# A change to a kernel

A Trainium2 kernel in raw Bass. Each change is traced through the code before it is run; then its result is given, and at the end why.

## The inputs

From the reference program:

~~~python
kernel_name = 'mk_seq_preln_d1_jaxref_r4_5c7816'
_drawn_inputs = setup_inputs
def setup_inputs(seed: int=0):
    np.random.seed(seed)
    _w = jnp.asarray
    def _L0_attn_setup():
        import jax, jax.numpy as jnp
        import numpy as np
        B, S, H = (2, 512, 512)
        NH, HD = (16, H // 16)
        WINDOW = 256
        THETA = 10000.0
        EPS = 1e-06
        def rmsnorm(x, w):
            var = jnp.mean(jnp.square(x), axis=-1, keepdims=True)
            return x * jax.lax.rsqrt(var + EPS) * w
        def rope(x, cos, sin):
            d2 = x.shape[-1] // 2
            x1, x2 = (x[..., :d2], x[..., d2:])
            c = cos[None, :, None, :]
            s = sin[None, :, None, :]
            return jnp.concatenate([x1 * c - x2 * s, x2 * c + x1 * s], axis=-1)
        key = jax.random.key(seed)
        k1, k2, k3 = jax.random.split(key, 3)
        sc = 1.0 / np.sqrt(H)
        return {'hidden_states': jax.random.normal(k1, (B, S, H), dtype=jnp.float32), 'Wqkv': jax.random.normal(k2, (H, 3 * H), dtype=jnp.float32) * sc, 'q_norm_w': jnp.ones((H,), dtype=jnp.float32), 'k_norm_w': jnp.ones((H,), dtype=jnp.float32), 'Wo': jax.random.normal(k3, (H, H), dtype=jnp.float32) * sc}
    _L0_attn_in = _L0_attn_setup()
    def _L0_ffn_setup():
        import jax, jax.numpy as jnp
        import numpy as np
        def ternary_quantize(t, threshold, scale):
            return jnp.where(t > threshold, scale, jnp.where(t < -threshold, -scale, 0.0)).astype(t.dtype)
        key = jax.random.key(seed)
        k1, k2, k3 = jax.random.split(key, 3)
        B, S, D = (4, 1024, 512)
        x = jax.random.normal(k1, (B, S, D), dtype=jnp.float32)
        weight = jax.random.normal(k2, (D, D), dtype=jnp.float32) * 0.02
        rram_variation = jax.random.normal(k3, (D, D), dtype=jnp.float32) * 0.05
        return {'x': x, 'weight': weight, 'rram_variation': rram_variation}
    _L0_ffn_in = _L0_ffn_setup()
    _d = {'L0_attn_hidden_states': _L0_attn_in['hidden_states'], 'L0_attn_Wqkv': _L0_attn_in['Wqkv'], 'L0_attn_q_norm_w': _L0_attn_in['q_norm_w'], 'L0_attn_k_norm_w': _L0_attn_in['k_norm_w'], 'L0_attn_Wo': _L0_attn_in['Wo'], 'L0_ffn_weight': _L0_ffn_in['weight'], 'L0_ffn_rram_variation': _L0_ffn_in['rram_variation']}
    _x0 = _d['L0_attn_hidden_states']
    _d['L0_attn_hidden_states'] = jax.random.normal(jax.random.fold_in(jax.random.key(seed), 1), (1, 2048, 512), dtype=_x0.dtype)
    del _x0
    return _d
def setup_inputs(seed=0):
    import zlib
    import numpy as np
    out = dict(_drawn_inputs(seed))
    spreads = {'L0_attn_q_norm_w': (1.0, 0.2), 'L0_attn_k_norm_w': (1.0, 0.2)}
    factors = {}
    for name, (base, spread) in spreads.items():
        noise = np.random.default_rng([zlib.crc32(name.encode()), seed]).standard_normal(out[name].shape)
        drawn = base * np.exp(spread * noise) if base else spread * noise
        out[name] = jnp.asarray(drawn.astype(out[name].dtype))
    for name, factor in factors.items():
        out[name] = (out[name] * factor).astype(out[name].dtype)
    return out
~~~

## The kernel

This version passes the check below. Parts that the changes do not touch are left out, as marked.

~~~python
from contextlib import ExitStack
import numpy as np
import concourse.bass as bass
from concourse import mybir
F32 = mybir.dt.float32
F32R = mybir.dt.float32r
BF16 = mybir.dt.bfloat16
U32 = mybir.dt.uint32
ALU = mybir.AluOpType
ACT = mybir.ActivationFunctionType
AX_X = mybir.AxisListType.X
P = 128
SEQ, DIM = 2048, 512
# ... lines 14 to 16 left out
TILES = SEQ // P
CHUNKS = DIM // P
GROUP = 512
GT = GROUP // P
GROUPS = SEQ // GROUP
# ... lines 22 to 33 left out
def build(nc, x_d, wqkv_d, qkw_d, wo_d, wf_d, rram_d, cos_d, sin_d, ident_d, out_d):
    ctx = ExitStack()
    with ctx:
        def sb(name, shape, dt=F32):
            return ctx.enter_context(nc.sbuf_tensor(name, shape, dt))
        def steps(name):
            return ctx.enter_context(nc.semaphore(name))
# ... lines 41 to 45 left out
        wqk = region_w[:, 0:8192].rearrange("p (s k n) -> p s k n", s=2, k=CHUNKS)
# ... lines 47 to 52 left out
        x_t = [region_t[:, 4096 * i:4096 * (i + 1)].rearrange("p (s k t) -> p s k t", s=2, k=CHUNKS)
# ... lines 54 to 56 left out
        region_o = sb("region_o", [P, 8192])
# ... lines 58 to 72 left out
        normed = sb("normed", [P, 4, GROUP])
        o_stage = normed[:, 2:4, :]
        out_stage = normed
        half_h = sb("half_h", [P, 4, GROUP], F32R)
# ... lines 77 to 109 left out
        psum = ctx.enter_context(nc.psum_tensor("psum", [P, 8, 512], F32))
        BANK_XT, BANK_LAST_XT, BANK_PAIR, BANK_RMS = 0, 1, 2, 6
        BANK_ST, BANK_O = 4, 7
        BANK_WO, BANK_XQ, BANK_FFN = 0, 7, 5
# ... lines 114 to 125 left out
        w_high, w_low, first_low = steps("w_high"), steps("w_low"), steps("first_low")
        bn, aggr, ln_dev, ln_rstd, xhat = (steps(n) for n in ("bn", "aggr", "ln_dev", "ln_rstd", "xhat"))
        xtr, xt_high, xt_low = steps("xtr"), steps("xt_high"), steps("xt_low")
        qk_mm, v_mm, v_out = steps("qk_mm"), steps("v_mm"), steps("v_out")
        roped, squared, rotated, sq_added = steps("roped"), steps("squared"), steps("rotated"), steps("sq_added")
# ... lines 131 to 158 left out
        def f32(ap):
            return ap.bitcast(F32)
# ... lines 161 to 163 left out
        def pair_bank(g, p):
            return BANK_PAIR + 2 * (BLOCKS.index((g, p)) % 2)
# ... lines 166 to 175 left out
        def v_bank(t):
            g, i = divmod(t, GT)
            return pair_bank(g, 4 + i // 2) + i % 2 if (g, 4 + i // 2) in BLOCKS else BANK_ST + (t + 1) % 2
# ... lines 179 to 182 left out
        def w_halves(p):
            for half in range(2):
                yield (qk_raw(p)[:, :, P * half:P * (half + 1)],
                       lambda s, half=half: wqk[:, s, :, 256 * p + P * half:256 * p + P * (half + 1)])
# ... lines 187 to 208 left out
        def half_from(h):
            return SEQ - GROUP if h == 0 else SEQ // 2
# ... lines 211 to 215 left out
        TERN_OPS = {t + 2 * i: (k, i) for k, t in enumerate(TERN) for i in range(4)}
# ... lines 217 to 222 left out
        after = {2 * c + half: 32 * c + 29 + PV_LAG + 6 * half for c in range(CHUNKS) for half in range(2)}
        after[2 * CHUNKS - 1] += 4
        LOAD_SUMS = {n + 3 - u % 2: u for u, n in after.items()}
        SLACK = [4, 4, 2, 0]
        RECIP = {n + 5 - u % 2 + SLACK[u // 2]: u for u, n in after.items()}
        STORE_RECS = {n + 6 - u % 2 + SLACK[u // 2]: u for u, n in after.items()}
        SPREAD = {n + 8 - u % 2 + SLACK[u // 2]: u for u, n in after.items()}
        DIVIDE = {n + 11 - u % 2 + 2 * q + 2 * SLACK[u // 2]: 2 * u + q for u, n in after.items() for q in range(2)}
        LAST_UNITS, STAGED_LAST = 2 * CHUNKS - 2, 4 * (2 * HEADS - 1) + 5 + PV_LAG
        EARLY_O = [STEPS - 3, STEPS + 1, STEPS + 5]
        SPLIT_O = [(g, c) for g in range(3) for c in range(CHUNKS - 1)] + [(g, CHUNKS - 1) for g in range(3)] + [
            (3, c) for c in range(CHUNKS)]
        BY_DVE = (0, CHUNKS - 1)
        LATE_SCALE = {1: 2, 2: 3, 3: 6, 4: 7}
        FILL_O = {STEPS + 2 * i: (2 + i % 2, [i // 2]) for i in range(5)}
        LATE_STORES = {6: 2, 12: 3, 18: 6, 22: 7}
        LAST = STEPS + 32
        WO_S = [16, 20, 24, 28]
        block = ctx.enter_context(nc.Block())
        @block.sync
        def _(eng):
            def load_x(g):
                for i in range(GT):
                    if g:
                        eng.wait_ge(xhat, GT * (g - 1) + i + 1)
# ... lines 248 to 253 stand in the diff
                eng.dma_start(stage_w[:, k % 2, 0:DIM], wo_d[P * k:P * (k + 1), :]).then_inc(a_wraw[k % 2], 16)
            def load_trig(g):
                cols = slice(GROUP * g, GROUP * (g + 1))
                eng.dma_start(trig[:, g % 2, 0, :], cos_d[:, cols]).then_inc(a_trig[g % 2], 16)
                eng.dma_start(trig[:, g % 2, 1, :], sin_d[:, cols]).then_inc(a_trig[g % 2], 16)
            def store_half(g, c):
                n = 8 * g + c
                qk, hg, half = c // 4, (c // 2) % 2, c % 2
                eng.wait_ge(q_high, place(n) + 1)
                low_wait(eng, n)
                stored = a_half if n < 8 * GROUPS - 4 else a_last
                for s, kept in enumerate((high_buffer(n), low_buffer(n))):
                    dst = qk_scr[qk, 8 * hg:8 * hg + 8, s, HALF * half:HALF * (half + 1), GROUP * g:GROUP * (g + 1)]
                    eng.dma_start(dst.rearrange("h d t -> d h t"), f32(kept)).then_inc(stored[n % 4], 16)
            w_rows = wqkv_d.rearrange("(k p) n -> p k n", p=P)
# ... lines 269 to 277 stand in the diff
            load_wqk(3)
            eng.dma_start(v_raw, w_rows[:, :, 2 * DIM:3 * DIM]).then_inc(a_wv, 16)
            eng.wait_ge(const_set, 4)
            eng.dma_start(ones_scr.rearrange("r (b t) -> (r b) t", t=P), ones[0:TILES, :]).then_inc(a_one, 16)
            for g in range(GROUPS):
                if g == 1:
                    eng.wait_ge(wv_low, CHUNKS)
                    for k in range(2):
                        load_wo(k)
                if g + 1 < GROUPS:
                    if 16 * (g - 1) + 15 >= 0:
                        eng.wait_ge(roped, 16 * (g - 1) + 16)
                    load_trig(g + 1)
                if g:
                    for c in range(4, 8 if g + 1 < GROUPS else 6):
                        store_half(g - 1, c)
                if g + 2 < GROUPS:
                    load_x(g + 2)
                if g + 1 < GROUPS:
                    for c in range(4):
                        store_half(g, c)
            def prepare_stack(i):
                eng.wait_ge(a_one, 16)
                if i < 2:
                    eng.wait_ge(qk_mm, 8 * GROUPS)
# ... lines 303 to 305 left out
            def load_columns(h, cols, landed):
                i = h % NSTACK
                for qk, stack, single, both in ((0, q_stack, 0, HEAD_DIM), (1, k_stack, 2 * HEAD_DIM, 0)):
                    eng.dma_start(f32(stack[i][single:single + HEAD_DIM, cols]), qk_scr[qk, h, 0, :, cols]).then_inc(landed, 16)
                    eng.dma_start(f32(stack[i][both:both + 2 * HEAD_DIM, cols]),
                                  qk_scr[qk, h].rearrange("s d t -> (s d) t")[:, cols]).then_inc(landed, 16)
            def load_stack(h, half):
# ... lines 313 to 315 left out
                if h:
                    load_columns(h, slice(SEQ // 2 * half, SEQ // 2 * (half + 1)), a_stack[i][half])
                elif half:
                    load_columns(h, slice(SEQ - GROUP, SEQ), a_stack[i][half])
                else:
                    load_columns(h, slice(0, SEQ // 2), a_stack[i][half])
                    load_columns(h, slice(SEQ // 2, SEQ - GROUP), a_middle)
# ... lines 323 to 347 left out
            def store_values(c):
                h, half = divmod(c, 2)
                tokens = slice(1024 * half, 1024 * (half + 1))
# ... lines 351 to 428 left out
                if t >= 7:
                    eng.wait_ge(out_s, t - 6)
                    eng.dma_start(out_tiles[t - 7], out_stage[:, (t - 7) % 4, :]).then_inc(a_out[(t - 7) % 4], 16)
            for t in range(TILES - 7, TILES):
                eng.wait_ge(out_s, t + 1)
                eng.dma_start(out_tiles[t], out_stage[:, t % 4, :]).then_inc(a_out[t % 4], 16)
            for i in range(4):
                eng.wait_ge(a_out[i], 16 * (TILES // 4))
        @block.tensor
        def _(eng):
            SPLIT = ((0, 0), (0, 1), (1, 0))
            def transpose_x(t):
                eng.wait_ge(xhat, t + 1)
                if t >= GT:
                    eng.wait_ge(xt_high, t)
                    eng.wait_ge(xt_low, t)
                for k in range(CHUNKS):
                    last = nc.tensor.transpose(psum[:, xt_bank(t), P * k:P * (k + 1)],
                                               x_hat[:, t % 2, P * k:P * (k + 1)], ident[:, :])
                last.then_inc(xtr, 1)
            def project_qk(g, p):
                pair_free(eng, g, p)
# ... lines 451 to 460 stand in the diff
                            last = nc.tensor.matmul(psum[:, pair_bank(g, p) + half, :], w,
                                                    x_t[g % 2][:, b, k, :], start=(k == 0 and a + b == 0),
                                                    stop=(k == CHUNKS - 1 and a == 1))
                    last.then_inc(qk_mm, 1)
            def project_v(t, parts=range(CHUNKS)):
                g, i = divmod(t, GT)
                if parts[0] > 0:
                    pass
                elif (g, 4 + i // 2) in BLOCKS:
                    pair_free(eng, g, 4 + i // 2)
                elif t < LATE_V + 2:
                    eng.wait_ge(roped, 16 * GROUPS - 4)
                    eng.wait_ge(squared, 8 * GROUPS - 2)
                else:
                    eng.wait_ge(v_out, t - 1)
                if g == 0:
                    eng.wait_ge(wv_high, CHUNKS)
                    eng.wait_ge(wv_low, CHUNKS)
                for k in parts:
                    for a, b in SPLIT:
                        last = nc.tensor.matmul(psum[:, v_bank(t), :], x_t[g % 2][:, b, k, P * i:P * (i + 1)],
                                                wv[:, a, k, :], start=(k == 0 and a + b == 0),
                                                stop=(k == CHUNKS - 1 and a == 1))
                if parts[-1] == CHUNKS - 1:
                    last.then_inc(v_mm, 1)
            def sum_squares(g, s):
# ... lines 487 to 489 left out
                for i in range(GT):
                    last = nc.tensor.matmul(psum[:, BANK_RMS + s, i:i + 1], sqsum[:, s, P * i:P * (i + 1)],
                                            ones[:, 0:1], start=True, stop=True)
                last.then_inc(sq_mm, 1)
            def rms_to_rows(g, s):
                eng.wait_ge(r_low, 2 * g + s + 1)
                nc.tensor.transpose(psum[0:2 * GT, BANK_RMS + s, 0:P], f32(rms_split[:, s, :]), ident[:, :]).then_inc(r_tr, 1)
            def spread_rms(g, s):
# ... lines 498 to 500 left out
                for i in range(GT):
                    last = nc.tensor.matmul(psum[:, BANK_RMS + s, P * i:P * (i + 1)], pick[:, i, :],
                                            rms_rows[:, s, :], start=True, stop=True)
                last.then_inc(rms_mm, 1)
            def scores(n):
                h, j = head_pair(n)
                if j == 0:
                    eng.wait_ge(filled, h + 1)
                    eng.wait_ge(a_ones[h % NSTACK], 16)
                if n == SEQ // 2 // (2 * P):
                    eng.wait_ge(a_middle, 64)
                if j in (0, half_from(h) // (2 * P)):
                    half = int(j > 0)
                    eng.wait_ge(a_stack[h % NSTACK][half], 64 * (h // NSTACK + 1))
                if n >= 2:
                    eng.wait_ge(maxed, n - 1)
                elif n == 0:
                    eng.wait_ge(xt_low, TILES)
                else:
                    eng.wait_ge(roped, 16 * GROUPS)
                    eng.wait_ge(squared, 8 * GROUPS)
                qs, ks = q_stack[h % NSTACK], k_stack[h % NSTACK]
                for e in range(2):
                    qt = 2 * j + e
                    k0 = max(0, qt - 2)
                    last = nc.tensor.matmul(psum[:, 2 * (n % 2) + e, P * (k0 - qt + 2):3 * P],
# ... lines 527 to 551 stand in the diff
                    sum_squares(g, 1)
                if g + 2 < GROUPS:
                    project_v(GT * g + 2)
                    project_v(GT * g + 3)
            def maxima_to_rows(c, s):
                h, half = divmod(c, 2)
                eng.wait_ge(maxed, 4 * c + 4)
                if s <= ST_LAG:
                    eng.wait_ge(v_out, TILES - 1)
                    if c:
                        eng.wait_ge(m_row, c)
                else:
                    eng.wait_ge(expd, 2 * (s - ST_LAG) - 1)
                nc.tensor.transpose(psum[0:PAIRS, rows_bank(s), 3 * P:4 * P],
                                    f32(neg_max[:, h % 2, PAIRS * half:PAIRS * (half + 1)]), ident[:, :]).then_inc(m_tr, 1)
            def transpose_w(i):
                k, d0 = divmod(i, 2)
                eng.wait_ge(w_tern, 4 * k + 4)
                return k, 2 * d0
            def scores_t(n):
                h, j = head_pair(n)
                c = 2 * h + min(2 * j + 3, TILES - 1) // PAIRS
# ... lines 574 to 581 left out
                for e in range(2):
# ... lines 583 to 590 left out
                    nc.tensor.matmul(psum[:, st_bank(m), 0:P * (q1 - kt)],
# ... lines 592 to 598 left out
            def times_v(n, part):
                h, j = head_pair(n)
                c = n // 4
                eng.wait_ge(selected, (2 * PAIRS - 1) * h + min(2 * (j - 1 + part) + 1, 2 * PAIRS - 2) + 1)
                if n % 4 == 1 and part == 0:
# ... lines 604 to 609 left out
                for i in (2 * part, 2 * part + 1):
                    for lane in range(2):
# ... lines 612 to 616 left out
                        for r, w in ((2 * lane, v[:, kt, HEAD_DIM * h:HEAD_DIM * (h + 1)]),
                                     (2 * lane + 1, ones[:, 0:HEAD_DIM])):
                            last = nc.tensor.matmul(psum[32 * r:32 * r + 32, BANK_O, at:at + P * width], w,
                                                    probs, start=start, stop=stop, tile_position=(0, 32 * r))
                if part:
                    last.then_inc(pv, 1)
# ... lines 623 to 651 left out
            def project_o(t, chunks):
                g, i = divmod(t, GT)
                if chunks[0] == 0:
                    if t >= FIRST_WO:
                        eng.wait_ge(x1_s, t - NWO + 1)
                    elif t in (0, 1, 6):
                        eng.wait_ge(expd, 2 * STEPS)
                        eng.wait_ge(m_row, 2 * HEADS)
                    elif t == 2:
# ... lines 661 to 663 left out
                    elif t == 4:
                        eng.wait_ge(maxed, STEPS)
                for c in chunks:
# ... lines 667 to 672 left out
                    for a, b in SPLIT:
                        last = nc.tensor.matmul(psum[:, wo_bank(t), :],
                                                o_split[g % 3][:, a, c, P * i:P * (i + 1)], wo[:, b, c, :],
                                                start=(c == 0 and a + b == 0), stop=(c == CHUNKS - 1 and a == 1))
                if chunks[-1] == CHUNKS - 1:
                    last.then_inc(wo_mm, 1)
            for s in range(STEPS + PV_LAG + 1):
# ... lines 680 to 684 left out
                elif s < STEPS:
# ... lines 686 to 691 left out
                if s in W_TR:
                    k, d0 = transpose_w(W_TR[s])
                    for e in range(2):
                        last = nc.tensor.transpose(psum[:, 2 * (s % 2) + e, 3 * P:4 * P],
                                                   w_fold[:, k % 2, P * (d0 + e):P * (d0 + e + 1)], ident[:, :])
                    last.then_inc(w_tr, 1)
                if n % 2 == 0 and 0 <= s - ST_LAG < STEPS:
                    scores_t(s - ST_LAG)
                if n > 0 and n % 2 == 0:
                    for part in range(2):
                        times_v(n - 1, part)
                if s in FILL_O:
                    project_o(*FILL_O[s])
            def transpose_xq(t):
# ... lines 706 to 710 left out
                for c in range(CHUNKS):
                    last = nc.tensor.transpose(psum[:, BANK_XQ, 0:DIM // 2].bitcast(BF16)[:, P * c:P * (c + 1)],
                                               xq[:, t % 6, P * c:P * (c + 1)], ident_bf[:, :])
                last.then_inc(xq_tr, 1)
            def ffn(t):
# ... lines 716 to 723 left out
                for c in range(CHUNKS):
                    for a in range(2):
                        last = nc.tensor.matmul(psum[:, BANK_FFN + 1 - t % 2, :], xq_t[t % 2][:, c, :], wf[:, a, c, :],
                                                start=(j == 0), stop=(j == 7))
                        j += 1
                last.then_inc(ffn_mm, 1)
# ... lines 730 to 741 left out
        def _(eng):
# ... lines 743 to 747 left out
            def ln_sqrt(g):
                eng.wait_ge(aggr, GT * g + 4)
                eng.wait_ge(ln_rstd, g + 1)
                nc.scalar.activation(dev[:, :], mean_var[:, :, 1], ACT.Sqrt, bias=ln_bias[:, 0:1]).then_inc(ln_dev, 1)
            def high_x(t):
                eng.wait_ge(xtr, t + 1)
                g, i = divmod(t, GT)
                if g >= 2:
                    eng.wait_ge(v_mm, GT * (g - 2) + 4)
                nc.scalar.copy(x_t[g % 2][:, 0, :, P * i:P * (i + 1)],
                                            psum[:, xt_bank(t), :].rearrange("p (k t) -> p k t", k=CHUNKS)).then_inc(xt_high, 1)
            def squares(g, p):
                for half in range(2):
                    c = 2 * p + half
                    eng.wait_ge(qk_mm, 8 * g + c + 1)
# ... lines 763 to 765 left out
                    nc.scalar.activation(square[:, half, :],
                                                      psum[:, pair_bank(g, p) + half, :],
                                                      ACT.Square).then_inc(squared, 1)
            def rms_sqrt(g, s):
                m = 2 * g + s
                eng.wait_ge(sq_mm, m + 1)
                if g:
                    eng.wait_ge(r_rec, m - 1)
                nc.scalar.activation(rms_dev[:, s, :], psum[:, BANK_RMS + s, 0:GT], ACT.Sqrt,
                                                bias=ln_bias[:, 1:2], scale=1.0 / DIM).then_inc(r_dev, 1)
            def rows_rms(g, s):
                eng.wait_ge(r_tr, 2 * g + s + 1)
                if g:
                    eng.wait_ge(rms_mm, 2 * (g - 1) + s + 1)
                nc.scalar.copy(rms_rows[:, s, :], psum[0:2 * GT, BANK_RMS + s, 0:P]).then_inc(r_row, 1)
            def evacuate_v(t):
                eng.wait_ge(v_mm, t + 1)
                nc.scalar.copy(v[:, t, :], psum[:, v_bank(t), :]).then_inc(v_out, 1)
            def high_qk(g, c):
                n = 8 * g + c
                eng.wait_ge(scaled, place(n) + 1)
                buffer_free(eng, n)
                if n >= 8 * GROUPS - 4:
                    eng.wait_ge(v_mm, GT * (GROUPS - 1))
                nc.scalar.copy(high_buffer(n), f32(low_buffer(n))).then_inc(q_high, 1)
            def high_w(p):
                eng.wait_ge(a_wqk[p], 16)
                for raw, kept in w_halves(p):
# ... lines 794 to 814 stand in the diff
                        high_qk(g - 1, 2 + 2 * p)
                        high_qk(g - 1, 3 + 2 * p)
                    if p < 2 and g == 0:
                        high_w(2 + p)
                    if p == 2 and g == 0:
                        eng.wait_ge(a_wv, 16)
                        for k in range(CHUNKS):
# ... lines 822 to 827 stand in the diff
                        high_qk(g, c)
                    rms_sqrt(g, 1)
                if g + 2 < GROUPS:
                    evacuate_v(GT * g + 2)
                    evacuate_v(GT * g + 3)
            g = GROUPS - 1
            rows_rms(g, 0)
            evacuate_v(LATE_V)
            rms_sqrt(g, 1)
            high_qk(g, 0)
            high_qk(g, 1)
            rows_rms(g, 1)
            evacuate_v(LATE_V + 1)
            high_qk(g, 4)
            high_qk(g, 5)
            nc.scalar.activation(exp_ready[:, 1:2], ln_bias[:, 0:1], ACT.Exp)
            evacuate_v(LATE_V + 2)
            evacuate_v(LATE_V + 3)
            high_qk(g, 2)
            high_qk(g, 3)
            evacuate_v(LATE_V + 4)
            high_qk(g, 6)
            high_qk(g, 7)
            def exponentials(n):
# ... lines 852 to 857 left out
                for e in range(2):
                    eng.wait_ge(st, 2 * n + e + 1)
                    cols = P * min(3, TILES - 2 * j - e)
                    nc.scalar.activation(prob[:, n % NPT, e, 0:cols], psum[:, st_bank(2 * n + e), 0:cols],
                                                   ACT.Exp, scale=SCALE).then_inc(expd, 1)
            def evacuate_rows(c, s):
# ... lines 864 to 866 left out
                nc.scalar.copy(max_rows[:, c % 2, :], psum[0:PAIRS, rows_bank(s), 3 * P:4 * P]).then_inc(m_row, 1)
# ... lines 868 to 871 left out
            def stage(c):
# ... lines 873 to 879 left out
                nc.scalar.copy(o_stage[:, c % 2, :], psum[:, BANK_O, :]).then_inc(staged, 1)
            def high_o(g, chunks):
                for c in chunks:
# ... lines 883 to 887 left out
                    nc.scalar.copy(o_split[g % 3][:, 0, c, :], o_t[:, c, GROUP * g:GROUP * (g + 1)]).then_inc(o_high, 1)
# ... lines 889 to 909 left out
            def row_stats(t):
                i = slice(t % 4, t % 4 + 1)
# ... lines 912 to 925 left out
            for t in range(TILES + 6):
                if t in copies:
                    u = copies[t]
                    eng.wait_ge(xq_tr, u + 1)
                    if u - 2 >= 0:
                        eng.wait_ge(ffn_mm, u - 1)
                    nc.scalar.copy(
                        xq_t[u % 2][:, :, :],
                        psum[:, BANK_XQ, 0:DIM // 2].bitcast(BF16).rearrange("p (c t) -> p c t", c=CHUNKS)).then_inc(xq_out, 1)
                if t in splits:
                    high_o(*splits[t])
                if t < TILES:
                    row_stats(t)
        @block.gpsimd
        def _(eng):
            nc.gpsimd.memset(ones[:, :], 1.0).then_inc(const_set, 1)
            nc.gpsimd.memset(ln_bias[:, 0:1], LN_EPS).then_inc(const_set, 1)
            nc.gpsimd.memset(ln_bias[:, 1:2], RMS_EPS).then_inc(const_set, 1)
            nc.gpsimd.memset(thresholds[:, 0:1], TH_X).then_inc(th_set, 1)
            nc.gpsimd.memset(thresholds[:, 1:2], -TH_X).then_inc(th_set, 1)
            nc.gpsimd.memset(mask[:, :, :], 1.0).then_inc(const_set, 1)
            eng.wait_ge(const_set, 4)
# ... lines 948 to 956 stand in the diff
                if g:
                    eng.wait_ge(scaled, 8 * (g - 1) + 2 * p + 2)
                eng.wait_ge(roped, 4 * m + 2)
                nc.gpsimd.tensor_tensor(unit[:, u, :], rope[:, 0, :], rope[:, 1, :], ALU.subtract).then_inc(rotated, 1)
                eng.wait_ge(roped, 4 * m + 4)
                nc.gpsimd.tensor_tensor(unit[:, u + 1, :], rope[:, 2, :], rope[:, 3, :], ALU.add).then_inc(rotated, 1)
            def add_squares(g, p):
                s = p // 2
                eng.wait_ge(squared, 8 * g + 2 * p + 2)
                if p % 2 == 0:
                    if g:
                        eng.wait_ge(sq_mm, 2 * (g - 1) + s + 1)
                    nc.gpsimd.tensor_tensor(sqsum[:, s, :], square[:, 0, :], square[:, 1, :], ALU.add).then_inc(sq_added, 1)
                else:
                    for half in range(2):
                        n = 6 * g + 3 * s + 1 + half
                        eng.wait_ge(sq_added, n)
                        nc.gpsimd.tensor_tensor(sqsum[:, s, :], sqsum[:, s, :], square[:, half, :],
                                                              ALU.add).then_inc(sq_added, 1)
            def low_qk(g, c):
                n = 8 * g + c
                if n not in LOW_DVE:
                    eng.wait_ge(q_high, place(n) + 1)
                    nc.gpsimd.tensor_tensor(low_buffer(n), f32(low_buffer(n)), f32(high_buffer(n)),
                                                       ALU.subtract).then_inc(q_low, 1)
# ... lines 982 to 994 left out
            def low_o(g, c):
                eng.wait_ge(o_high, SPLIT_O.index((g, c)) + 1)
                nc.gpsimd.tensor_tensor(o_split[g % 3][:, 1, c, :], o_t[:, c, GROUP * g:GROUP * (g + 1)],
                                                   f32(o_split[g % 3][:, 0, c, :]), ALU.subtract).then_inc(o_low, 1)
# ... lines 999 to 1016 left out
        def _(eng):
            vec = nc.vector
            def ln_stats(g, tiles=range(GT)):
                for i in tiles:
                    eng.wait_ge(a_x[i], 16 * (g + 1))
                    if GT * (g - 1) + i >= 0:
                        eng.wait_ge(xhat, GT * (g - 1) + i + 1)
                    vec.bn_stats(stats[:, i, :], x_in[:, i, :]).then_inc(bn, 1)
                for i in tiles:
                    eng.wait_ge(bn, GT * g + i + 1)
                    vec.bn_aggr(mean_var[:, i, :], stats[:, i, :]).then_inc(aggr, 1)
            def first_recip(half):
                eng.wait_ge(ln_dev, half + 1)
                vec.reciprocal(rstd[:, 2 * half:2 * half + 2], dev[:, 2 * half:2 * half + 2]).then_inc(ln_rstd, 1)
            def ln_recip(g):
                eng.wait_ge(ln_dev, g + 2)
                vec.reciprocal(rstd[:, :], dev[:, :]).then_inc(ln_rstd, 1)
            def normalise(t):
                g, i = divmod(t, GT)
                eng.wait_ge(ln_rstd, g + 2 if g else i // 2 + 1)
                if t - 2 >= 0:
                    eng.wait_ge(xtr, t - 1)
                vec.tensor_scalar(x_hat[:, t % 2, :], x_in[:, i, :], mean_var[:, i, 0:1],
                                            rstd[:, i:i + 1], ALU.subtract, ALU.mult).then_inc(xhat, 1)
            def low_x(t):
                g, i = divmod(t, GT)
                eng.wait_ge(xt_high, t + 1)
                vec.tensor_tensor(x_t[g % 2][:, 1, :, P * i:P * (i + 1)],
                                              psum[:, xt_bank(t), :].rearrange("p (k t) -> p k t", k=CHUNKS),
                                              f32(x_t[g % 2][:, 0, :, P * i:P * (i + 1)]), ALU.subtract).then_inc(xt_low, 1)
            def rope_products(g, p):
                m = 4 * g + p
                banks = pair_bank(g, p)
# ... lines 1050 to 1055 stand in the diff
                    vec.scalar_tensor_tensor(rope[:, i, :], psum[:, banks + half, :],
                                                        qkw[:, 2 * p + half:2 * p + half + 1],
                                                        trig[:, g % 2, s, :], ALU.mult, ALU.mult).then_inc(roped, 1)
            def rms_recip(g, s):
                m = 2 * g + s
                eng.wait_ge(r_dev, m + 1)
                vec.reciprocal(rms_rec[:, s, :], rms_dev[:, s, :]).then_inc(r_rec, 1)
                eng.wait_ge(r_rec, m + 1)
                if g:
                    eng.wait_ge(r_tr, m - 1)
                vec.tensor_copy(rms_split[:, s, 0:GT], rms_rec[:, s, :]).then_inc(r_high, 1)
                eng.wait_ge(r_high, m + 1)
                vec.tensor_tensor(rms_split[:, s, GT:2 * GT], rms_rec[:, s, :], f32(rms_split[:, s, 0:GT]),
                                  ALU.subtract).then_inc(r_low, 1)
            def scale_qk(g, c):
                n, s = 8 * g + c, c // 4
                eng.wait_ge(rms_mm, 2 * g + s + 1)
                eng.wait_ge(rotated, n + 1)
                buffer_free(eng, n)
                vec.tensor_tensor(f32(low_buffer(n)), unit[:, c, :], psum[:, BANK_RMS + s, :],
                                              ALU.mult).then_inc(scaled, 1)
            def low_qk(chunks):
                for n in chunks:
                    eng.wait_ge(q_high, place(n) + 1)
                    vec.tensor_tensor(low_buffer(n), f32(low_buffer(n)), f32(high_buffer(n)),
                                                 ALU.subtract).then_inc(k_low, 1)
            def low_w(k):
                for i, (raw, kept) in enumerate(w_halves(k)):
# ... lines 1084 to 1101 stand in the diff
                              ident[0:2 * GT, 0:GT].rearrange("p (i o) -> p i o", o=1).to_broadcast([2 * GT, GT, P]),
                              ident[0:2 * GT, GT:2 * GT].rearrange("p (i o) -> p i o", o=1).to_broadcast([2 * GT, GT, P]),
                              ALU.add).then_inc(pick_set, 1)
            for g in range(GROUPS):
                more = g + 1 < GROUPS
# ... lines 1107 to 1121 stand in the diff
                    if p < 2 and g == 0:
                        low_w(2 + p)
                    if p == 2 and g == 0:
                        for k in range(CHUNKS):
                            eng.wait_ge(wv_high, k + 1)
                            vec.tensor_tensor(wv[:, 1, k, :], v_raw[:, k, :], f32(wv[:, 0, k, :]),
                                                          ALU.subtract).then_inc(wv_low, 1)
                    if p == 2:
# ... lines 1130 to 1135 stand in the diff
            low_qk(LOW_DVE[1:3])
            def fill(h):
                if h:
                    eng.wait_ge(maxed, PAIRS * h - 1)
                vec.memset(psum[:, 0:2, 0:P], LOWEST).then_inc(filled, 1)
            def merge(n):
                eng.wait_ge(score, n + 1)
                if n in W_TR:
                    eng.wait_ge(w_tr, W_TR[n] + 1)
                vec.copy_predicated(psum[:, 2 * (n % 2):2 * (n % 2) + 2, 0:P], mask[:, :, :].bitcast(U32),
                                                psum[:, 2 * (n % 2):2 * (n % 2) + 2, 2 * P:3 * P]).then_inc(merged, 1)
            def maximum(n):
                h, j = head_pair(n)
                slot = 2 * (n % 2)
                eng.wait_ge(merged, n + 1)
                if h >= 2 and j % 4 == 0:
                    eng.wait_ge(m_tr, 2 * (h - 2) + j // 4 + 1)
                if j == 0:
                    vec.tensor_reduce(neg_max[:, h % 2, 0:1], psum[:, slot, 0:P], axis=AX_X, op=ALU.max, negate=True)
                    vec.tensor_reduce(neg_max[:, h % 2, 1:2], psum[:, slot + 1, 0:2 * P], axis=AX_X,
                                                 op=ALU.max, negate=True).then_inc(maxed, 1)
                else:
                    vec.tensor_reduce(neg_max[:, h % 2, 2 * j:2 * j + 2], psum[:, slot:slot + 2, 0:2 * P],
                                                 axis=AX_X, op=ALU.max, negate=True).then_inc(maxed, 1)
            def ternary_w(k, i):
# ... lines 1161 to 1169 left out
                elif i == 1:
                    vec.tensor_scalar(w, w, -TH_W, SC_W, ALU.is_lt, ALU.mult).then_inc(w_tern, 1)
                elif i == 2:
                    vec.tensor_tensor(fold, fold, w, ALU.subtract).then_inc(w_tern, 1)
                else:
                    vec.tensor_tensor(fold, fold, var, ALU.add).then_inc(w_tern, 1)
            def split_wf(i, s):
                k, d0 = i // 2, 2 * (i % 2)
                eng.wait_ge(w_tr, i + 1)
                for e in range(2):
                    src = psum[:, 2 * (s % 2) + e, 3 * P:4 * P]
# ... lines 1181 to 1183 left out
                    vec.scalar_tensor_tensor(wf[:, 1, d0 + e, P * k:P * (k + 1)], src, SC_X, f32(high),
                                                         ALU.mult, ALU.subtract).then_inc(wf_low, 1)
# ... lines 1186 to 1190 left out
            def divide(i):
                c, g = divmod(i, GROUPS)
                cols = slice(GROUP * g, GROUP * (g + 1))
                eng.wait_ge(a_bc[i // 2 % 2], 64 * (i // 4 + 1))
                eng.wait_ge(a_stage[i // 2 % 2], 32 * (4 * c + 4))
                vec.tensor_tensor(o_t[:, c, cols], o_t[:, c, cols], rec_bc[:, cols], ALU.mult).then_inc(o_done, 1)
# ... lines 1197 to 1201 left out
            for s in range(STEPS):
# ... lines 1203 to 1208 left out
                if s in WO_S:
                    k = WO_S.index(s)
                    eng.wait_ge(wo_high, k + 1)
                    vec.tensor_tensor(wo[:, 1, k, :], stage_w[:, k % 2, 0:DIM], f32(wo[:, 0, k, :]),
                                                  ALU.subtract).then_inc(wo_low, 1)
# ... lines 1214 to 1221 left out
            def residual(t):
# ... lines 1223 to 1226 left out
                vec.tensor_tensor(x1[:, t % 8, :], psum[:, wo_bank(t), :], x3[:, t % 4, :], ALU.add).then_inc(x1_s, 1)
            def quantise(t):
# ... lines 1229 to 1232 left out
                vec.scalar_tensor_tensor(bounds, thresholds[:, :], dev[:, t % 4:t % 4 + 1],
                                         row_mean[:, t % 4:t % 4 + 1].to_broadcast([P, 2]), ALU.mult, ALU.subtract).then_inc(limit_s, 1)
# ... lines 1235 to 1239 left out
                vec.scalar_tensor_tensor(xq[:, t % 6, :], x1[:, t % 8, :], bounds[:, 0:1], below[:, t % 2, :],
                                         ALU.is_gt, ALU.subtract).then_inc(xq_s, 1)
            def result(t):
# ... lines 1243 to 1245 left out
                vec.tensor_tensor(out_stage[:, t % 4, :], psum[:, BANK_FFN + 1 - t % 2, :], x1[:, t % 8, :],
# ... lines 1247 to 1251 left out
            vec.tensor_tensor(o_split[0][:, 1, CHUNKS - 1, :], o_t[:, CHUNKS - 1, 0:GROUP],
                              f32(o_split[0][:, 0, CHUNKS - 1, :]), ALU.subtract).then_inc(o_low_dve, 1)
# ... lines 1254 to 1295 left out
~~~

## The check

Each version is built for the chip and then run in the instruction-level simulator with its race detector on. The run must end, and the outputs must be finite and agree with the reference within bounds. A version can fail by a data race, a semaphore race, a deadlock, NaN or inf, wrong values, a read of memory that it has not written, or a refusal by the build. The simulator fills memory that was never written with NaN and refuses most reads of bytes that still belong to an earlier tile. The race detector takes semaphore waits and drains, with what follows from them, as order. Queue order serves between TensorE's matmuls and transposes, except in the row-tile case below; on another engine it does not order a compute instruction's write after an earlier compute instruction's read, whatever the distance. It also counts as data races, when nothing orders them, two engines on one PSUM bank and 32-partition quadrant, reads included; two matmuls from different row tiles of one tiling mode into one bank and quadrant; and two Pool instructions in which different Q7 cores both read or both write the same 16 partitions, the cores being counted from each operand's start partition. A wait on an engine's compute instruction covers its earlier compute instructions. Most reads of SBUF or PSUM bytes last written under another tensor's name are refused, padding included.

## Change 1, to the kernel above

~~~diff
--- before.py
+++ after.py
@@ -248,6 +248,7 @@
                     eng.dma_start(x_in[:, i, :], x_tiles[GT * g + i]).then_inc(a_x[i], 16)
                     if g == 0 and i == 1:
                         eng.dma_start(ident[:, :], ident_d).then_inc(a_const, 16)
+                        load_wqk(0)
             def load_wo(k):
                 if k >= 2:
                     eng.wait_ge(wo_low, k - 1)
@@ -269,9 +270,8 @@
             def load_wqk(p):
                 eng.dma_start(qk_raw(p), w_rows[:, :, 256 * p:256 * (p + 1)]).then_inc(a_wqk[p], 16)
             load_x(0)
-            load_wqk(0)
+            load_wqk(1)
             eng.dma_start(qkw[:, :], qkw_d).then_inc(a_qkw, 16)
-            load_wqk(1)
             load_trig(0)
             load_x(1)
             load_wqk(2)
@@ -451,10 +451,10 @@
                 for half in range(2):
                     if g == 0:
                         eng.wait_ge(w_high, 2 * p + half + 1)
-                        if p == 0:
-                            eng.wait_ge(first_low, half + 1)
+                        if p == 1:
+                            eng.wait_ge(first_low, 2 + half + 1)
                         else:
-                            eng.wait_ge(w_low, 2 * (p - 1) + half + 1)
+                            eng.wait_ge(w_low, 2 * (p - 2) + half + 1)
                     for k in range(CHUNKS):
                         for a, b in SPLIT:
                             w = wqk[:, a, k, 256 * p + P * half:256 * p + P * (half + 1)]
@@ -527,25 +527,56 @@
                                             qs[0:STACKED, P * qt:P * (qt + 1)],
                                             ks[0:STACKED, P * k0:P * (qt + 1)], start=True, stop=True)
                 last.then_inc(score, 1)
+            def first_qk(part, half, terms):
+                cols = slice(GROUP // 2 * part, GROUP // 2 * (part + 1))
+                for j in terms:
+                    a, b = FIRST_SPLIT[j]
+                    if a:
+                        eng.wait_ge(first_low, half + 1)
+                    elif b:
+                        eng.wait_ge(xt_low, 2 * part + 2)
+                    else:
+                        eng.wait_ge(w_high, half + 1)
+                        eng.wait_ge(xt_high, 2 * part + 2)
+                    for k in range(CHUNKS):
+                        last = nc.tensor.matmul(psum[:, pair_bank(0, 0) + half, cols],
+                                                wqk[:, a, k, P * half:P * (half + 1)], x_t[0][:, b, k, cols],
+                                                start=(j == 0 and k == 0), stop=(b == 1 and k == CHUNKS - 1))
+                if part and 2 in terms:
+                    last.then_inc(qk_mm, 1)
+            FIRST_SPLIT = ((0, 0), (1, 0), (0, 1))
             eng.wait_ge(a_const, 16)
             eng.wait_ge(const_set, 4)
-            for t in range(GT):
-                transpose_x(t)
+            transpose_x(0)
+            transpose_x(1)
+            first_qk(0, 0, (0, 1))
+            first_qk(0, 1, (0, 1))
+            transpose_x(2)
+            transpose_x(3)
+            first_qk(0, 0, (2,))
+            first_qk(0, 1, (2,))
             for g in range(GROUPS):
                 eng.wait_ge(xt_high, GT * g + 4)
-                eng.wait_ge(xt_low, GT * g + 4)
+                if g:
+                    eng.wait_ge(xt_low, GT * g + 4)
                 for p in range(4):
-                    project_qk(g, p)
+                    if (g, p) == (0, 0):
+                        first_qk(1, 0, (0, 1, 2))
+                        first_qk(1, 1, (0, 1, 2))
+                    else:
+                        project_qk(g, p)
                     if p == 2:
                         sum_squares(g, 0)
-                    if g + 1 < GROUPS:
-                        transpose_x(GT * (g + 1) + p)
+                    if g + 1 < GROUPS and (g or p):
+                        transpose_x(GT * (g + 1) + p - (g == 0))
                     if g and p == 0:
                         rms_to_rows(g - 1, 1)
                     if g and p == 1:
                         spread_rms(g - 1, 1)
                 if g + 1 < GROUPS:
                     project_v(GT * g)
+                    if g == 0:
+                        transpose_x(2 * GT - 1)
                     rms_to_rows(g, 0)
                     project_v(GT * g + 1)
                     spread_rms(g, 0)
@@ -794,21 +825,25 @@
                     nc.scalar.copy(kept(0), raw).then_inc(w_high, 1)
             nc.scalar.activation(exp_ready[:, 0:1], ln_bias[:, 0:1], ACT.Sqrt)
             first_sqrt(0)
+            high_w(0)
+            high_x(0)
+            high_x(1)
+            high_w(1)
             first_sqrt(1)
-            high_x(0)
-            high_w(0)
-            for t in range(1, GT):
-                high_x(t)
-            high_w(1)
+            high_x(2)
+            high_x(3)
             for g in range(GROUPS):
-                if g + 1 < GROUPS:
-                    ln_sqrt(g + 1)
+                if g:
+                    if g + 1 < GROUPS:
+                        ln_sqrt(g + 1)
                 for p in range(4):
                     squares(g, p)
+                    if (g, p) == (0, 0):
+                        ln_sqrt(1)
                     if p == 2:
                         rms_sqrt(g, 0)
-                    if g + 1 < GROUPS:
-                        high_x(GT * (g + 1) + p)
+                    if g + 1 < GROUPS and (g or p):
+                        high_x(GT * (g + 1) + p - (g == 0))
                     if g and p == 0:
                         rows_rms(g - 1, 1)
                     if g and p in (1, 2):
@@ -822,6 +857,8 @@
                             nc.scalar.copy(wv[:, 0, k, :], v_raw[:, k, :]).then_inc(wv_high, 1)
                 if g + 1 < GROUPS:
                     evacuate_v(GT * g)
+                    if g == 0:
+                        high_x(2 * GT - 1)
                     rows_rms(g, 0)
                     evacuate_v(GT * g + 1)
                     for c in range(4):
@@ -948,9 +985,10 @@
             nc.gpsimd.affine_select(out=mask[:, :, :], in_=mask[:, :, :], compare_op=ALU.is_ge,
                                                   fill=0.0, base=0, pattern=[[0, 2], [-1, P]],
                                                   channel_multiplier=1).then_inc(mask_set, 1)
-            for i, (raw, kept) in enumerate(w_halves(0)):
-                eng.wait_ge(w_high, i + 1)
-                nc.gpsimd.tensor_tensor(kept(1), raw, f32(kept(0)), ALU.subtract).then_inc(first_low, 1)
+            for p in range(2):
+                for i, (raw, kept) in enumerate(w_halves(p)):
+                    eng.wait_ge(w_high, 2 * p + i + 1)
+                    nc.gpsimd.tensor_tensor(kept(1), raw, f32(kept(0)), ALU.subtract).then_inc(first_low, 1)
             def rotate(g, p):
                 m = 4 * g + p
                 u = 4 * (p // 2) + 2 * (p % 2)
@@ -1050,6 +1088,8 @@
                 eng.wait_ge(squared, 8 * g + 2 * p + 2)
                 eng.wait_ge(a_trig[g % 2], 32 * (g // 2 + 1))
                 eng.wait_ge(a_qkw, 16)
+                if m == 0:
+                    eng.wait_ge(first_low, 4)
                 for i, (half, s) in enumerate(((0, 0), (1, 1), (1, 0), (0, 1))):
                     if m:
                         eng.wait_ge(rotated, 2 * (m - 1) + i // 2 + 1)
@@ -1084,18 +1124,17 @@
                     eng.wait_ge(w_high, 2 * k + i + 1)
                     vec.tensor_tensor(kept(1), raw, f32(kept(0)), ALU.subtract).then_inc(w_low, 1)
             ln_stats(0, range(2))
-            ln_stats(0, range(2, 3))
             first_recip(0)
             normalise(0)
             normalise(1)
+            ln_stats(0, range(2, 3))
             ln_stats(0, range(3, 4))
+            low_x(0)
             first_recip(1)
             normalise(2)
-            low_x(0)
             normalise(3)
             for t in range(1, GT):
                 low_x(t)
-            low_w(1)
             eng.wait_ge(a_const, 16)
             vec.tensor_copy(ident_bf[:, :], ident[:, :]).then_inc(ident_cast, 1)
             vec.tensor_tensor(pick[:, :, :],
@@ -1107,15 +1146,18 @@
                 t = GT * (g + 1)
                 if more:
                     ln_stats(g + 1)
+                    if g == 0:
+                        rope_products(0, 0)
                     ln_recip(g + 1)
                     normalise(t)
                     normalise(t + 1)
                 for p in range(4):
-                    rope_products(g, p)
-                    if more:
-                        low_x(t + p)
-                        if p < 2:
-                            normalise(t + 2 + p)
+                    if g or p:
+                        rope_products(g, p)
+                    if more and (g or p):
+                        low_x(t + p - (g == 0))
+                        if p - (g == 0) < 2:
+                            normalise(t + 2 + p - (g == 0))
                     if g and p in (1, 2):
                         scale_qk(g - 1, 2 + 2 * p)
                         scale_qk(g - 1, 3 + 2 * p)
@@ -1130,6 +1172,8 @@
                         rms_recip(g, 0)
                         if not more:
                             low_qk(LOW_DVE[:1])
+                if g == 0:
+                    low_x(2 * GT - 1)
                 for c in range(4 if more else 2):
                     scale_qk(g, c)
                 rms_recip(g, 1)
~~~

### Trace

1. Hunks in order.
 - Sync `load_x`: `load_wqk(0)` now follows `ident` at `g == 0 and i == 1`.
 - Sync top level: `load_wqk(1)` moves ahead of `qkw`.
 - PE `project_qk`: p=1 waits on `first_low` 3, 4; p=2, 3 wait on `w_low` 1..4.
 - PE: new `first_qk`, which splits block (0,0) into two 256-column parts. The transposes of tiles 4..7 are shifted.
 - ACT preamble: reordered. `ln_sqrt(1)` goes after `squares(0, 0)`, and `high_x` of tiles 4..7 is shifted.
 - ACT: `high_x(7)` comes after `evacuate_v(0)`.
 - Pool: `first_low` now covers p=0 and 1, reaching 4.
 - DVE `rope_products`: wait `first_low` 4 at m=0.
 - DVE preamble: reordered, `low_w(1)` removed.
 - DVE loop: `rope_products(0, 0)` earlier, `low_x` and `normalise` shifted, `low_x(7)` after the loop.

2. Names and loads. `load_wqk` is defined before the call `load_x(0)`, so the closure resolves. The x DMAs of g=0 have no wait, so x0, x1, ident, w0, x2, x3, w1 all issue. Each panel keeps its own `a_wqk[p]`, incremented once. The calls are p=0 in `load_x` (g==0 only), then 1, 2, 3. No double load.

3. Weight semaphores. ACT runs `high_w(0)`, `high_w(1)`, then 2 and 3, so `w_high` 1..8 keeps panel order. Pool waits `2 * p + i + 1` = 1, 2, 3, 4 and raises `first_low` to 4. DVE runs only `low_w(2)` and `low_w(3)`, so `w_low` ends at 4. PE p=2 waits 1, 2 and p=3 waits 3, 4. p=1 waits `first_low, 2 + half + 1` = 3, 4. Every printed wait matches its producer.

4. Accumulation in `first_qk`. Does `start` on part 1 destroy part 0? Half 0 uses one bank of the pair and half 1 the next.
 - Part 0: terms 0 and 1 give eight matmuls on columns 0:256, `start` only at j=0, k=0. Term 2 later adds four and stops at k=3.
 - Part 1 starts on columns 256:512 only after part 0's term 2 has issued.
 - The Trainium skill's PSUM page says `first_mm` clears the bank's written bits, not its data. Part 0 is never accumulated again, so its data stay.
 - Between the two pieces of part 0 no `first_qk` start touches that bank again, so term 2 adds.
 - The products are high·high, low-w·high-x and high-w·low-x, the same three as `SPLIT`.
 The accumulation arithmetic holds.

5. Operand readiness. Part 0 reads tiles 0 and 1: `xt_high` 2 at term 0, `first_low` 1 or 2 at term 1, `xt_low` 2 at term 2. Part 1 reads tiles 2 and 3: `xt_high` 4 and `xt_low` 4. The dropped outer `xt_low` wait at g=0 is replaced by term 2's. `qk_mm` is raised only with `part and 2 in terms`, giving 1 and 2 as `squares(0, 0)` expects.

6. Do transposes 2 and 3 land in the bank pair now holding partial sums? Formerly all four transposes were evacuated before block (0,0) began. Now `transpose_x(2)` and `(3)` run while part 0 is open. `pair_bank` gives 2 + 2·(index % 2); `xt_bank` lies in left-out lines. The printed constants name `BANK_XT` 0 and `BANK_LAST_XT` 1, outside the pair banks 2..5, but the choice for t=2, 3 is not printed. Undecided; no fault is shown.

7. Preamble progress.
 - DVE: stats 0, 1; `first_recip(0)` needs `ln_dev` 1 from ACT's `first_sqrt(0)`, whose body is left out; its half-wise use fits two tiles.
 - `normalise(0)`, `(1)` let PE transpose 0, 1. ACT does `high_w(0)`, `high_x(0)`, `high_x(1)`, `high_w(1)`, needing only DMAs and `xtr` 2.
 - DVE `low_x(0)` needs `xt_high` 1. `first_recip(1)` needs `first_sqrt(1)`, whose tiles 2 and 3 were aggregated before `low_x(0)`.
 - `normalise(2)`, `(3)` need `xtr` 1, 2. PE before transpose 2 needs `w_high` 2, `xt_high` 2 and `first_low` 2, none depending on tile 2.
 - PE term 2 needs `xt_low` 2; DVE reaches `low_x(1)` after `normalise(3)`, which does not wait on it.
 No cycle.

8. Group 0 loop, first trip. DVE `ln_stats(1)` gives `aggr` 8, then `rope_products(0, 0)` waits `squared` 2, which needs `qk_mm` 2, `xt_low` 4 and `xt_high` 4, all earlier. `first_low` 4 needs `w_high` 4 only. ACT `ln_sqrt(1)` follows the squares, needing `aggr` 8 and `ln_rstd` 2. Then `ln_recip(1)` gets `ln_dev` 3. The `rstd` overwrite follows `xhat` waits inside `ln_stats(1)`; the `dev` overwrite follows `ln_rstd` 2.

9. Tile shift. PE transposes 4, 5, 6 at p=1, 2, 3 and 7 after `project_v(0)`. ACT `high_x` follows the same list, with 7 after `evacuate_v(0)`. DVE `low_x` is 4, 5, 6 and then 7; `normalise` is 4, 5 before the loop and 6, 7 at p=1, 2. `normalise(7)` waits `xtr` 6, from transpose 5 at p=2, and follows `low_x(5)`. Transpose 7 waits `xhat` 8 and both evacuation counts 7; DVE has run `low_x(6)` at p=3. `low_x(7)` needs `high_x(7)`, which needs `v_mm` 1, which needs `wv_low` 4 from p=2. At g=1 transposes resume with tile 8, and `xt_low` 8 is reached. At g=2 the expressions reduce to `GT * 3 + p`, tiles 12..15; at g=3 none.

10. Removed order of `low_w(1)`. DVE formerly finished reading raw panel 1 before any `roped`. Now Pool reads it. If `unit` or `rope` shares those bytes (layout left out), a queue alone gives no write-after-read order. DVE's `wait_ge(first_low, 4)` precedes the first rope product, and `rotate(0, 0)` waits `roped` 2, so both writers follow Pool's reads, and through `w_high` ACT's reads. `high_x(4)` is covered too: transpose 4 follows `project_qk(0, 1)`, which waits `first_low` 4. `squares(0, 0)` is not ordered after Pool's reads of panel 1; that is safe only if `square` shares no bytes with the raw panel (layout left out).

11. Bank ownership. ACT's first square reads half 0's bank after `qk_mm` 1 while PE writes half 1's bank. DVE's rope reads wait for both squares. `low_x` still waits `xt_high`, so ACT and DVE take each transpose bank in turn. Pool's added subtractions use SBUF operands of the kinds already used there, from the same start partitions.

12. Forecast. Counts, shifted tiles and group flags agree and no cycle appears. The riskiest new access is part 0's open accumulation beside transposes 2 and 3, resting on an unprinted bank choice. The riskiest aliasing access is closed by `eng.wait_ge(first_low, 4)`. A pass is expected; the likeliest alternative is that those banks coincide.

Verdict before the run: it passes the check (chance of passing: 77 in 100).

### Result

The version passed the check.

## Why change 1 passed

A near version failed with a data race:

~~~text
RaceCondition: Single-core race (core 0)
WRITE(region_o) without proper synchronization with prior op READ(region_o) which is Pool instruction #15, but this WRITE is only synchronized with Pool instructions through #14.
Prior Instruction I-6109 :  PL TensorTensor wait:S[w_high]>=3 out=[dt.float32r@region_w_set+4352:[[12288, 128], [1024, 4], [1, 128]]] in=[dt.float32@region_o_set+1024:[[8192, 128], [256, 4], [1, 128]], dt.float32@region_w_set+256:[[12288, 128], [1024, 4], [1, 128]]] op=AluOpType.subtract  update:S[first_low]++1
[cut]
~~~

From that version to this one:

~~~diff
--- before.py
+++ after.py
@@ -1089,4 +1089,6 @@
                 eng.wait_ge(a_trig[g % 2], 32 * (g // 2 + 1))
                 eng.wait_ge(a_qkw, 16)
+                if m == 0:
+                    eng.wait_ge(first_low, 4)
                 for i, (half, s) in enumerate(((0, 0), (1, 1), (1, 0), (0, 1))):
                     if m:
~~~

The easiest place to break was the raw bytes of weight panel 1. Before the change DVE made that low part with `low_w(1)`, ahead of its first rope product. Now Pool makes it, in `for p in range(2):`, while `rope_products(0, 0)` also moves ahead of the rest of group 0's DVE work.

The first block supplies too little order. `squared` 2 follows `qk_mm` 2, and `first_qk` waits only for `first_low` 1 and 2. Pool's panel 1 subtractions are the third and fourth.

The near version differs only by lacking `if m == 0: eng.wait_ge(first_low, 4)`. Its message names Pool #15, waiting `w_high` >= 3 and raising `first_low`, reading `region_o_set+1024` and writing `region_w_set+4352`. With s stride 4096, 4352 is 4096 + 256, the low part of panel 1's half 0. The later write to `region_o` was ordered only through Pool #14, which fits `first_low` 2. The writer is cut from the message; likely it is the DVE rope product, since the wait that clears the race stands before it.

The deciding rule comes from the stated check and the message: a write must be ordered after another engine's earlier read of the same bytes. `first_low` 4 covers both reads. Pool's `rotate(0, 0)` follows through `roped` 2, and `high_x(4)` through `project_qk(0, 1)`, which waits for `first_low` 4.

On a chip. No chip run of this version is shown, and a pass in the simulator leaves that open.

The trace in hindsight. The forecast was right. Step 10 decided it: it saw that Pool now reads raw panel 1, asked whether later buffers share its bytes, and closed that with `eng.wait_ge(first_low, 4)`. Step 10's aliasing was conditional because the layout is left out; the near message confirms that the raw panel lies in `region_o` and that a later write meets it. Step 6 left the banks of transposes 2 and 3 open on the unprinted `xt_bank`; the pass shows no clash in the simulator with the open part 0 sums. Step 7 rested partly on the left-out body of `first_sqrt`; the run ended, so no deadlock arose there. Step 12 ranked the bank doubt above the aliasing one, though the near run shows the aliasing wait was essential.

To carry over. When reading a raw staging buffer moves to another engine and a later write of reused bytes moves earlier, count the semaphore value that covers the last read and check that the first writer waits for that value.
